# A change to a kernel

A Trainium2 kernel in Tile. Each change is traced through the code before it is run; then its result is given, and at the end why.

## The inputs

From the reference program:

~~~python
kernel_name = 'mk_hybrid_d1_jaxref_r8_64bb93'
~~~

The reference program's inputs, by name, type and shape:

~~~text
L0_attn_a_x: float32 [8, 512, 128]
L0_attn_a_Wq: float32 [128, 128]
L0_attn_a_Wk: float32 [128, 128]
L0_attn_a_Wv: float32 [128, 128]
L0_attn_a_Wb: float32 [16, 128]
L0_attn_a_Wo: float32 [128, 128]
L0_attn_a_conv_q: float32 [128, 4]
L0_attn_a_conv_k: float32 [128, 4]
L0_attn_a_conv_v: float32 [128, 4]
L0_attn_a_o_norm_w: float32 [8]
L0_attn_b_Wq: float32 [128, 128]
L0_attn_b_Wk: float32 [128, 128]
L0_attn_b_Wv: float32 [128, 128]
L0_attn_b_Wo: float32 [128, 128]
L0_attn_b_bo: float32 [128]
L0_ffn_Wg: float32 [128, 8]
L0_ffn_W1: float32 [8, 128, 256]
L0_ffn_W2: float32 [8, 256, 128]
~~~

## The kernel

This version passes the check below. Parts that the changes do not touch are left out, as marked.

~~~python
import math
import re
from contextlib import ExitStack
import concourse.bass as bass
import concourse.tile as tile
from concourse import mybir
from concourse.masks import make_identity
from concourse._compat import with_exitstack
F32 = mybir.dt.float32
BF16 = mybir.dt.bfloat16
I32 = mybir.dt.int32
AF = mybir.ActivationFunctionType
ALU = mybir.AluOpType
AX = mybir.AxisListType
PSUM = bass.MemoryType.PSUM
DRAM = bass.MemoryType.DRAM
P = 128
NH = 16
HD = 8
NB = 8
CH = 64
HB = 4
NE = 8
NF = 256
V1 = HD + 1
TK = 4
SUB = 4
# ... lines 28 to 30 left out
AHEAD_BY = 3
GENERAL = 5
SETS = 3
BUSY = 0.7
TURNED = {"f0": 1, "g0": 1, "f7": 1, "g7": 1}
# ... lines 36 to 56 stand in the diff
X_LANDS = 5.0
SWITCH = 0.3
MODE = 0.14
DEPENDENT = 0.07
# ... lines 61 to 67 stand in the diff
    ("beside",): -5,
    ("ending",): 4,
    ("f", 0): -43, ("f", 1): 17, ("f", 2): -3, ("f", 3): -3, ("f", 4): -3, ("f", 5): 15, ("f", 6): 309, ("f",
# ... lines 71 to 88 left out
def after(engine):
# ... lines 90 to 93 left out
    at = None
# ... lines 95 to 97 left out
        self.state, self.key, self.part, self.steps = state, key, part, steps
        self.on = None
        self.done = self.spawned = 0
class Weaver:
# ... lines 102 to 106 left out
        self.now, self.on, self.lag = 0.0, None, 0.0
# ... lines 108 to 111 left out
    def took(self, engine, us, lag=0.1, table=None, lands=0.0):
        free = self.clock.get(engine, 0.0)
        if engine == "PE":
            if table != self.mode:
                self.mode = table
                free += MODE
        elif table and served(table, self.table) != self.table:
            self.table = served(table, self.table)
            free += 1.3
        start = max(free, self.now + after(engine) if engine == self.on else self.seen())
        start = snapped(start)
        self.clock[engine] = start + us
        step = self.stream.key, self.stream.done
        self.steps.append((engine, us, table, self.waited(engine), step, start))
        self.stream.done += 1
        self.now, self.on, self.lag = start + us + lands, engine, lag
        self.since, self.causes = self.now, [(len(self.steps) - 1, lands, lag, engine)]
    def waited(self, engine=None):
# ... lines 130 to 135 left out
    def overlaps(self, us):
        self.clock["PE"] -= us
        self.now -= us
# ... lines 139 to 151 left out
        for i, us, lag, on in self.causes + [(i, us, 0.0, None) for i, us in causes]:
# ... lines 153 to 156 left out
    def state(self):
        return self.now, self.on, self.lag, self.since, self.causes
    def spawn(self, steps, part=None):
        ended = Event()
        def run():
            yield from steps
            ended.at, ended.causes = self.seen(), self.waited()
        of = self.stream
        self.live.append(Stream(self.state(), (*of.key, of.spawned), part or of.part, run()))
        of.spawned += 1
        return ended
    def run(self):
# ... lines 169 to 180 left out
        while self.live:
# ... lines 182 to 186 left out
            if one.on == "PE" and self.waiting:
                self.waiting(starts[one] - self.clock.get("PE", 0.0))
# ... lines 189 to 205 left out
    def before_end(self):
# ... lines 207 to 214 left out
        while able:
            one = max(able, key=lambda i: (snapped(min(due[i], free[self.steps[i][0]])), self.steps[i][5], i))
            able.remove(one)
            engine, us, _, causes, step, _ = self.steps[one]
# ... lines 219 to 226 left out
class Slots:
    def __init__(self, weaver, pool, shape, key, n, held=None):
        self.weaver, self.pool, self.shape, self.key, self.held = weaver, pool, shape, key, held
# ... lines 230 to 233 left out
    def take(self, name):
        while not self.free:
            yield self.freed
        at, i = min(self.free)
        self.free.remove((at, i))
        self.weaver.joins(at, self.causes[i])
        if self.held:
            t = self.held[i]
        else:
            t = self.pool.tile(self.shape, F32, tag=f"{self.key}{i}", name=f"{self.key}_{name}")
        self.taken[id(t)] = t, i
        return t
    def need(self, n):
        while len(self.free) < n:
            yield self.freed
    def give(self, t):
        _, i = self.taken.pop(id(t))
        self.free.append((self.weaver.seen(), i))
        self.causes[i] = self.freed.causes = self.weaver.waited()
        self.freed.at = self.weaver.seen()
        self.freed = Event()
class Shape:
# ... lines 256 to 264 left out
    def rearrange(self, pattern, **sizes):
        old, new = (
            [part.strip("()").split() for part in re.findall(r"\(.*?\)|\w+", side)]
            for side in pattern.split("->")
        )
        for parts, n in zip(old, self.shape):
            known = math.prod(sizes[p] for p in parts if p in sizes)
            sizes.update({p: n // known for p in parts if p not in sizes})
        return Shape(math.prod(sizes[p] for p in parts) for parts in new)
    def unsqueeze(self, at):
        return Shape(self.shape[:at] + (1,) + self.shape[at:])
    def to_broadcast(self, shape):
        return Shape(shape)
class Quiet:
    def tile(self, shape, *args, **kw):
        return Shape(shape)
# ... lines 281 to 292 left out
        self.weaver, self.engine, self.key = weaver, engine, key
# ... lines 294 to 300 left out
def free_size(ap):
    n = 1
    for d in ap.shape[1:]:
        n *= d
    return n
def duration(key, op, args, kw):
    if op == "dma_start":
        return key, 0.4, 0.0, None, LANDS
    if key == "PE":
        mode = args[0].shape[0], args[2 if op == "matmul" else 1].shape[0]
        mode = None if mode == (P, P) else mode
        if op == "transpose":
            return key, 0.115, 0.2
        return key, max(free_size(args[2]) * 1.68e-3, 0.225), 0.2, mode
    out = args[0] if args else kw["out"]
    n = free_size(out)
    if op == "tensor_reduce":
        n = free_size(args[1])
# ... lines 319 to 330 stand in the diff
        return key, 0.2, 0.0
    return key, 0.12 + n * 1.04e-3, 0.0
@with_exitstack
# ... lines 334 to 336 left out
        weaver = Weaver(chains, {})
# ... lines 338 to 344 left out
        for _ in range(n):
# ... lines 346 to 366 left out
):
    nc = tc.nc
    B, T, D = x.shape
    NCH = T // CH
    ND = NH * HD
    const = ctx.enter_context(tc.tile_pool(name="const", bufs=1))
    dram = ctx.enter_context(tc.tile_pool(name="dram", bufs=2, space=DRAM))
    xp = ctx.enter_context(tc.tile_pool(name="xp", bufs=LEAD + 2))
    work = ctx.enter_context(tc.tile_pool(name="work", bufs=1))
    small = ctx.enter_context(tc.tile_pool(name="small", bufs=1))
    pair = ctx.enter_context(tc.tile_pool(name="pair", bufs=2))
    slots = ctx.enter_context(tc.tile_pool(name="slots", bufs=1))
    ps = ctx.enter_context(tc.tile_pool(name="ps", bufs=1, space=PSUM))
    factors = ps.tile([P, 2, 2, SUB, TK, HD], F32, name="factors")
    spawn = weaver.spawn
    pe = Timed(weaver, nc.tensor, "PE")
# ... lines 383 to 399 left out
    weaver.table = "sqrt"
# ... lines 401 to 408 left out
    ident = const.tile([P, P], F32, name="ident")
# ... lines 410 to 413 left out
    tri = const.tile([P, P], F32, name="tri")
# ... lines 415 to 425 left out
    nc.gpsimd.affine_select(
        out=hmask, in_=hmask, compare_op=ALU.is_ge, fill=0.0, base=HD - 1,
        pattern=[[HD, NH], [0, V1]], channel_multiplier=-1,
    )
    heads = const.tile([P, 32], F32, name="heads")
    nc.gpsimd.memset(heads, 0.0)
    nc.gpsimd.tensor_copy(heads[:, 0:NH], hmask[:, :, HD])
    wbeta = const.tile([P, 32], F32, name="wbeta")
    nc.gpsimd.memset(wbeta, 0.0)
    nc.gpsimd.tensor_copy(wbeta[:, 0:NH], wa[:, 3 * D :])
    rank = const.tile([P, HB, NE], F32, name="rank")
    for e in range(NE):
        nc.vector.memset(rank[:, :, e : e + 1], float(NE - e))
    mhalf = const.tile([P, HB], F32, name="mhalf")
    nc.gpsimd.memset(mhalf, -0.5)
# ... lines 441 to 447 stand in the diff
    nc.gpsimd.memset(late, 0.0)
    halo = const.tile([P, 3, NB, 3], F32, name="halo")
    nc.gpsimd.memset(halo, 0.0)
    sbd = const.tile([P, NB, NH, V1], F32, name="sbd")
# ... lines 452 to 457 stand in the diff
    long_banks = held_in(7 - GENERAL, [P, 512], "y", ps)
    ys = held_in(4, [P, NB, CH], "y")
    narrows = held_in(2, [P, P], "narrow")
    cvs = held_in(2, [P, NB, CH + 3], "cv")
    sts = held_in(3, [P, SUB + 1, HD, HD], "st")
    terms_ = held_in(2, [P, SUB, HD, HD, TK + 1], "terms")
    kts = held_in(2, [P, SUB, HD, TK], "kt")
    pjs = held_in(2, [P, SUB, TK, HD, V1], "pj")
    pos = held_in(1, [P, TK, SUB, HD, HD], "po")
    mns = held_in(1, [P, 4 * D], "mn")
# ... lines 468 to 474 stand in the diff
    hTs = held_in(HIDDEN, [P, HB * P], "hT")
    xns = held_in(LANES + 1, [P, HB, D], "xn")
    ms = [held_in(2, [P, HB, D], f"m{i}") for i in range(SETS)]
    wts = held_in(ROWS, [P, 2 * NF], "wt")
    sets = Slots(weaver, None, None, "set", SETS, list(range(SETS)))
    def loading_later_weights():
        for w, by in ((wb, b_wT), (wob, b_woT), (bob, b_bo.to_broadcast([P, D]))):
# ... lines 482 to 484 left out
        for e in range(NE):
            for to, by in [(slice(0, NF), f_w1[e])] + [
                (slice(NF + f * D, NF + (f + 1) * D), f_w2[e, f * P : (f + 1) * P, :]) for f in range(2)
# ... lines 488 to 493 left out
    def weights_of_taps():
        for s in (1, 2, 0):
            if s == 1:
                weaver.goes_on(WA_LANDS)
            pt = yield from banks.take(f"wa_{s}")
# ... lines 499 to 506 left out
            pt = yield from banks.take(f"wc_{s}")
# ... lines 508 to 515 left out
    def centred(w, n, name):
        pt = yield from banks.take(f"cw_{name}")
# ... lines 518 to 526 left out
    def fire(*key):
        fired(*key).at, fired(*key).causes = weaver.seen(), weaver.waited()
# ... lines 529 to 531 left out
    def layer_norm(xt, name, tag):
        mean = small.tile([P, HB], F32, tag="mean" + tag, name=f"mean_{name}")
        for j in range(HB):
            yield "ACT"
            act.activation(
                squares, xt[:, j, :], AF.Identity, scale=-(float(D) ** -1.5),
                accum_out=mean[:, j : j + 1],
            )
        ss = small.tile([P, HB], F32, tag="ss" + tag, name=f"ss_{name}")
        for j in range(HB):
            yield "ACT"
            act.activation(
                squares, xt[:, j, :], AF.Square, bias=mean[:, j : j + 1], scale=float(D) ** -0.5,
                accum_out=ss[:, j : j + 1],
            )
        rs = small.tile([P, 2, HB], F32, tag="rs" + tag, name=f"rs_{name}")
# ... lines 548 to 554 stand in the diff
        for j in range(HB):
            yield "ACT"
            act.activation(
                xn[:, j, :], xt[:, j, :], AF.Identity, bias=rs[:, 1, j : j + 1],
                scale=rs[:, 0, j : j + 1],
            )
        return xn
    def first_layer_norm(xt):
        seen = small.tile([P, HB, 6], F32, tag="seen", name="seen")
        mv = small.tile([P, HB, 2], F32, tag="mv", name="mv")
        yield "DVE"
        for j in range(HB):
            yield "DVE"
            dve.bn_stats(seen[:, j], xt[:, j, :])
# ... lines 569 to 579 left out
        for j in range(HB):
            yield "DVE"
            dve.tensor_scalar(
                xn[:, j, :], xt[:, j, :], mv[:, j, 0:1], rs[:, j : j + 1], ALU.subtract, ALU.mult
            )
        return xn
    def inverse_deviation(xt, mean, name, tag, rs=None):
        nb = xt.shape[1]
        ss = small.tile([P, HB], F32, tag="ss" + tag, name=f"ss_{name}")[:, 0:nb]
        for j in range(nb):
            yield "ACT"
            act.activation(
                squares, xt[:, j, :], AF.Square, bias=mean[:, j : j + 1], scale=float(D) ** -0.5,
                accum_out=ss[:, j : j + 1],
            )
        if rs is None:
            rs = small.tile([P, HB], F32, tag="rs" + tag, name=f"rs_{name}")[:, 0:nb]
# ... lines 597 to 603 stand in the diff
            pe.matmul(
                out[32 * g : 32 * (g + 1), 0:P], w, src[:, g * P : (g + 1) * P], start=True, stop=True
            )
            if g:
                weaver.overlaps(0.185)
    def halves(out, w, src):
        for g in range(4):
            pe.matmul(
                out[32 * g : 32 * (g + 1), 0:P], w, src[:, g : NB : 4], start=True, stop=True
            )
            if g:
                weaver.overlaps(0.185)
    def transposed(src, dst, name, n=None):
        n = n or src.shape[1]
        pt = yield from banks.take(f"pt_{name}")
# ... lines 619 to 626 left out
    NS = CH // TK
    ready = {}
    def prepare(c):
# ... lines 630 to 633 left out
        xt = xp.tile([P, HB, D], F32, tag="x", name=f"x_{n}")
# ... lines 635 to 641 left out
        xnT = work.tile([P, NB, CH + 3], F32, tag="xnTa", name=f"xnT_{n}")
        pt = yield from banks.take(f"pt_{n}")
# ... lines 644 to 654 left out
        y_of, of = {}, {}
        def taken():
# ... lines 657 to 660 left out
            of["qk"] = pair.tile([P, 2, HD, CH], F32, tag="qk", name=f"qk_{c}", bufs=1)
            of["vv"] = pair.tile([P, HD, CH], F32, tag="vv", name=f"vv_{c}", bufs=1)
            of["be"] = pair.tile([P, CH], F32, tag="be", name=f"be_{c}", bufs=1)
            of["kq"] = pair.tile([P, 2, CH, HD], F32, tag="kq", name=f"kq_{c}", bufs=AHEAD_BY)
# ... lines 665 to 667 left out
            of["nrm"] = pair.tile([P, 2, CH], F32, tag="nrm", name=f"nrm_{c}", bufs=AHEAD_BY)
            of["qks"] = pair.tile([P, TK, NS], F32, tag="qk0", name=f"qk0_{c}", bufs=AHEAD_BY)
# ... lines 670 to 685 left out
        def norms_of(s, y):
# ... lines 687 to 693 left out
            yield "POOL" if CLAMP_ON_POOL else "DVE"
# ... lines 695 to 698 left out
        def near_norms(s, k):
            nrm = of["nrm"]
            flat = of["sq"][s].rearrange("p t d -> p (t d)")
            yield "ACT"
            act.activation(flat, k.rearrange("p d t -> p (d t)"), AF.Square)
            yield "DVE"
            dve.tensor_reduce(nrm[:, s], flat.rearrange("p (d t) -> p t d", d=HD), AX.X, ALU.add)
            weaver.took("DVE", 0.4)
# ... lines 707 to 712 stand in the diff
                yield fired("squared", c, s)
            yield fired("over heads", c, 0)
            pq = pair.tile([P, CH, HD], F32, tag="t80", name=f"pq_{c}", bufs=1)
            flat = pq.rearrange("p t d -> p (t d)")
            by_step = flat.rearrange("p (b i s) -> p b i s", b=NB, i=TK)
            yq, yk = (y_of[s].rearrange("p b (s i) -> p b s i", i=TK) for s in range(2))
            for to, i, j in ((0, 0, 0), (1, 1, 1), (2, 1, 0), (3, 2, 3)):
                yield "POOL"
                pool.tensor_tensor(by_step[:, :, to], yq[:, :, :, i], yk[:, :, :, j], ALU.mult)
                weaver.took("POOL", 0.2)
# ... lines 723 to 827 left out
        def back():
# ... lines 829 to 851 left out
            W = pair.tile([P, CH, 2 * HD], F32, tag="W", name=f"W_{c}", bufs=AHEAD_BY)
# ... lines 853 to 891 left out
        def substituted(W, kn, spare, kk):
            ns = W.shape[1] // TK
# ... lines 894 to 900 left out
            dve.tensor_tensor(pr, W2[:, :, 1, 0:HD], k2[:, :, 0, :], ALU.mult)
            yield "DVE"
            dve.tensor_reduce(kk[:, 0:n2], pr, AX.X, ALU.add)
            yield "DVE"
            dve.tensor_tensor(
                w01, W2[:, :, 0, :], kk[:, 0:n2].unsqueeze(2).to_broadcast([P, n2, 2 * HD]), ALU.mult
            )
            yield "DVE"
            dve.tensor_tensor(W2[:, :, 1, :], W2[:, :, 1, :], w01, ALU.add)
            pr = spare.rearrange("p (s i j) d -> p s i j d", i=2, j=2)
            for i in range(2):
                yield "DVE"
                dve.tensor_tensor(
# ... lines 914 to 919 stand in the diff
            taken = spare.rearrange("p (s i w) d -> p s i (w d)", i=2, w=2)
            for j in range(2):
                yield "DVE"
                dve.tensor_tensor(
                    taken, W4[:, :, j, :].unsqueeze(2).to_broadcast([P, ns, 2, 2 * HD]),
                    kk2[:, :, :, j].unsqueeze(3).to_broadcast([P, ns, 2, 2 * HD]), ALU.mult,
                )
                yield "DVE"
                dve.tensor_tensor(W4[:, :, 2:4, :], W4[:, :, 2:4, :], taken, ALU.add)
        spawn(back())
        yield from all_of([fired("projected", c, i) for i in range(4)])
    def preparing():
        if TAPS_ON_PE:
            spawn(weights_of_taps())
        for c in range(NCH):
# ... lines 935 to 938 left out
            if c == 0:
                spawn(loading_later_weights())
                def centring():
                    yield from centred(wg[:, 0:NE], NE, "wg")
                    yield fired("wb")
                    yield from centred(wb, 3 * D, "wb")
                    for e in range(NE):
                        yield fired("expert", e)
                        yield from centred(resident[e][:, 0:NF], NF, f"w1_{e}")
                        fire("resident", e)
                spawn(centring())
# ... lines 950 to 956 stand in the diff
                yield fired("all ready", 0)
            yield "ACT"
            act.copy(Wk, Wp[:, g * SUB : (g + 1) * SUB, :, 0:HD])
# ... lines 960 to 965 stand in the diff
                kt.rearrange("p s d i -> p s i d"), knp[:, g * SUB : (g + 1) * SUB]
            )
            weaver.took("POOL" if on else "ACT", 0.13)
        return pj, Wk, kt, spawn(values(), ("values",))
    def beside(slot, S):
        yield "ACT"
# ... lines 972 to 977 stand in the diff
            yield ("recur", c)
            yield fired("ready", c)
            if c >= 3:
                yield fired("added", c - 3)
            Wp, knp, qnp, nrm, qk = ready.pop(c)
# ... lines 983 to 988 stand in the diff
                s0 = g * SUB
                st = after
                last = c + 1 == NCH and g + 1 == NS // SUB
                if not last:
                    after = yield from sts.take(f"{c}_{g + 1}")
# ... lines 994 to 1007 stand in the diff
                        S.unsqueeze(1).to_broadcast([P, TK, HD, HD]),
                        Wk[:, s].unsqueeze(2).to_broadcast([P, TK, HD, HD]),
                        ALU.mult,
# ... lines 1011 to 1016 stand in the diff
                        vg[:, s].rearrange("p i m -> p m i").unsqueeze(2)
                        .to_broadcast([P, HD, HD, TK]),
                        kt[:, s].unsqueeze(1).to_broadcast([P, HD, HD, TK]),
                        ALU.mult,
# ... lines 1021 to 1034 stand in the diff
                        weaver.pauses(2.0)
                        if c > 0:
                            yield fired("vn", c - 1)
                        if not vns:
                            vns.append(pair.tile([P, NS, TK, HD], F32, tag="vn", name=f"vn_{c}", bufs=1))
# ... lines 1040 to 1045 stand in the diff
                    po = yield from pos.take(f"{c}_{g}")
                    terms_of = po.rearrange("p j s m d -> p (j s m d)").rearrange(
                        "p (d j s m) -> p d j s m", d=HD, j=TK, s=SUB
                    )
                    def output(i):
                        for j in range(2):
                            yield "POOL"
                            q = qnp[:, s0 : s0 + SUB, 2 * i + j, :]
                            if c in SUMS_ON_PE:
                                pool.tensor_tensor(
                                    terms_of[:, :, 2 * i + j],
                                    st[:, i : i + SUB].rearrange("p s m d -> p d s m"),
                                    q.rearrange("p s d -> p d s").unsqueeze(3)
# ... lines 1059 to 1065 stand in the diff
                                q.unsqueeze(2).to_broadcast([P, SUB, HD, HD]), ALU.mult,
                            )
                        if not (WHOLE_SUMS or c in SUMS_ON_PE):
                            yield "DVE"
                            dve.tensor_reduce(
                                op[:, s0 : s0 + SUB, 2 * i : 2 * i + 2, :].rearrange("p s j m -> p j s m"),
                                po[:, 2 * i : 2 * i + 2], AX.X, ALU.add,
                            )
                    multiplied = [spawn(output(i)) for i in range(2)]
                    yield from all_of(multiplied)
                    sts.give(st)
                    to = op[:, s0 : s0 + SUB].rearrange("p s j m -> p j s m")
                    if c in SUMS_ON_PE:
                        ps_o = yield from banks.take(f"po_{c}_{g}")
                        sums = ps_o[:, 0 : SUB * TK * HD]
                        yield "PE"
                        for d in range(HD):
                            pe.matmul(sums, ident, terms_of[:, d].rearrange("p j s m -> p (j s m)"), start=(d == 0), stop=(d == HD - 1))
                        yield "ACT"
                        act.copy(to, sums.rearrange("p (j s m) -> p j s m", j=TK, s=SUB))
                        banks.give(ps_o)
                    elif WHOLE_SUMS:
                        yield "DVE"
                        dve.tensor_reduce(to, po, AX.X, ALU.add)
# ... lines 1090 to 1095 stand in the diff
    def ending(c, vns, o, op, nrm, qk, summed):
        yield fired("prepared", c)
        by = [qk[:, i].unsqueeze(2).to_broadcast([P, NS, HD]) for i in range(TK)]
        yield from all_of(summed)
        if c > 0:
            yield fired("delta", c - 1)
        vn = vns[0]
        oc = pair.tile([P, NS, TK, HD], F32, tag="so", name=f"oc_{c}", bufs=1)
        dve, on = (pool, "POOL") if c in CORRECTED_ON_POOL else (dve_, "DVE")
        yield on
        dve.tensor_tensor(
            oc[:, :, 0:2, :], vn[:, :, 0:2, :],
            qk[:, 0:2].rearrange("p i s -> p s i").unsqueeze(3).to_broadcast([P, NS, 2, HD]),
# ... lines 1109 to 1130 left out
        act.activation(rms, rms, AF.Sqrt, scale=1.0 / HD)
        yield "DVE"
        dve.reciprocal(rms, rms)
        on = pair.tile([P, HD, CH], F32, tag="so", name=f"on_{c}", bufs=1)
        yield "DVE"
        dve.tensor_tensor(
            on.rearrange("p m t -> p t m"), o, rms.unsqueeze(2).to_broadcast([P, CH, HD]), ALU.mult
        )
        weaver.took("DVE", 0.35)
# ... lines 1140 to 1142 left out
        sco = dram.tile([NB, NH * HD, CH], F32, tag="sco", name=f"sco_{c}")
        yield "SP"
        sp.dma_start(sco.rearrange("b (h m) t -> (b h) m t", m=HD), on)
        oT = work.tile([P, NB, CH], F32, tag="oT", name=f"oT_{c}", bufs=2)
        yield "SP"
# ... lines 1148 to 1161 stand in the diff
            banks.give(pt)
            yield "SP"
            for b in range(nb):
                sp.dma_start(
                    scw[:, b * P : (b + 1) * P], cT[b * NE : (b + 1) * NE]
# ... lines 1167 to 1169 left out
        def expert(e):
            if e < TURNED.get(name[:2], 0):
                taken = yield from m_.take(f"xs_{name}_{e}")
                xs = taken[:, 0:nb]
                yield "POOL"
# ... lines 1175 to 1191 left out
        py = yield from long_banks.take(f"py_{name}")
        summed = None
        for i in range(2 * NE):
# ... lines 1195 to 1218 left out
            summed = spawn(second())
# ... lines 1220 to 1225 left out
        pt = yield from banks.take(f"pty_{name}")
# ... lines 1227 to 1233 left out
    def moe(xt, name, tag):
        nb = xt.shape[1]
        xnT_ = yield from xns.take(f"xnT_{name}")
        xnT = xnT_.rearrange("p b d -> p (b d)")
        yield from transposed(xt, xnT, name)
        own = yield from sets.take(name)
        tag = f"s{own}"
        m_ = ms[own]
# ... lines 1242 to 1265 left out
        def row(key):
            return small.tile([P, HB], F32, tag=key + tag, name=f"{key}_{name}")[:, 0:nb]
# ... lines 1268 to 1295 left out
        def first_of_largest(p, k):
# ... lines 1297 to 1304 left out
            dve.tensor_tensor(marked, marked, rank[:, 0:nb], ALU.mult)
            r = row(f"r{k}")
            yield "DVE"
            dve.tensor_reduce(r, marked, AX.X, ALU.max)
# ... lines 1309 to 1311 left out
        m1 = yield from first_of_largest(lg, 0)
        lg2 = small.tile([P, HB, NE], F32, tag="lg2" + tag, name=f"lg2_{name}")[:, 0:nb]
        yield "DVE"
# ... lines 1315 to 1321 stand in the diff
        dve.tensor_tensor(
            weighed, hots, wk.unsqueeze(3).to_broadcast([P, 2, nb, NE]), ALU.mult
        )
# ... lines 1325 to 1331 stand in the diff
        po = yield from banks.take(f"po_{name}")
        yield "PE"
        whole = name in ADDED_ON_PE
        rows = xt.rearrange("p b d -> p (b d)")
        if whole:
            pe.matmul(po[:, 0 : nb * D], ident, rows, start=True, stop=False)
# ... lines 1338 to 1349 left out
    def attend(c, lo, r, xnT, rk, rq, att):
# ... lines 1351 to 1355 left out
        v1 = yield from vs.take(n)
        mn = yield from mns.take(n)
        queries, keys = (
# ... lines 1359 to 1362 left out
        def project():
# ... lines 1364 to 1382 left out
            for sign in (1, 0):
                for scale, part in zip(scales, parts):
                    yield "ACT"
                    act.activation(
                        mn[:, part] if sign else pp[:, part], pp[:, part], AF.Relu,
                        scale=scale[:, sign : sign + 1],
# ... lines 1389 to 1400 left out
        def elus():
            yield fired("exponentials", n)
            yield "DVE"
            dve.tensor_tensor(ph, pp_of[0], mn, ALU.add)
            banks.give(pp_of[0])
        pp_of = []
        projecting = spawn(project())
        adding = spawn(elus())
        if c == 0:
            yield from all_of([fired("projected", TAPS_ON_PE - 1, s) for s in range(3)])
        kv = yield from kvs.take(n)
        def outer(w):
            yield adding
            yield projecting
            yield "POOL"
# ... lines 1416 to 1455 stand in the diff
                if i == 0:
# ... lines 1457 to 1466 stand in the diff
            for i in range(2):
                pe.transpose(pt[:, i * P : (i + 1) * P], queries[:, i], ident)
# ... lines 1469 to 1475 stand in the diff
        yield from all_of(summed)
        kvs.give(kv)
        dn = yield from dns.take(n)
        if c > 0:
            yield turned
            pS_ = yield from banks.take(f"pS_{n}")
            pS = pS_[:, 0 : 2 * NH * V1].rearrange("p (i h e) -> p i h e", i=2, h=NH)
            yield "PE"
            if c not in ADDED_ON_DVE:
                pe.matmul(
                    pS.rearrange("p i h e -> p (i h e)"), ident, nd.rearrange("p i h e -> p (i h e)"),
# ... lines 1487 to 1499 left out
        sums = nd if c == 0 else pS
# ... lines 1501 to 1516 left out
        def keep():
            if c + 1 < NCH:
                sb = sbd[:, 2 * j : 2 * j + 4].rearrange("p (w i) h e -> p i w (h e)", w=2)
                yield from banks.need(2)
                pus, sums = [], []
# ... lines 1522 to 1526 left out
                on_pe = c > 0 and c not in KEPT_ON_DVE
# ... lines 1528 to 1557 left out
    def linear_attention(c, lo, xt, tag):
        nb = xt.shape[1]
# ... lines 1560 to 1562 left out
        xnT_ = yield from xns.take(f"xnT_{n}")
        xnT = xnT_.rearrange("p b d -> p (b d)")
# ... lines 1565 to 1580 left out
        rk, rq = (
            small.tile([P, 2, HB], F32, tag=key + tag, name=f"{key}_{n}")[:, :, 0:nb]
            for key in ("rk", "rq")
        )
        if on_dve:
            seen = small.tile([P, HB, 6], F32, tag="seen" + tag, name=f"seen_{n}")
            mv = small.tile([P, HB, 2], F32, tag="mv" + tag, name=f"mv_{n}")
            for k in range(nb):
                yield "DVE"
                dve.bn_stats(seen[:, k], xt[:, k])
            for k in range(nb):
                yield "DVE"
                dve.bn_aggr(mv[:, k], seen[:, k])
# ... lines 1594 to 1600 stand in the diff
        pool.tensor_scalar(rk[:, 1], rk[:, 0], -1.0, None, ALU.mult)
        for i in range(2):
            for w in range(2):
# ... lines 1604 to 1606 left out
        yield "POOL"
        pool.tensor_tensor(xt, xt, bob.unsqueeze(1).to_broadcast([P, nb, D]), ALU.add)
        att = yield from xns.take(f"att_{n}")
        fire("att", c, lo)
        yield from all_of([spawn(attend(c, lo, r, xnT, rk, rq, att)) for r in range(nb // 2)])
        pt = yield from banks.take(f"pt_t_{n}")
        yield "PE"
        by_half = pt.rearrange("p (r w i t) -> p r i w t", w=2, i=2, t=CH)
        for at in range(nb):
# ... lines 1616 to 1636 left out
    def of_rows(c, lo, nb, tag):
        n = f"{c}" if nb == HB else f"{c}_{lo}"
        part = c + lo / HB
        xt = xts[c][:, lo : lo + nb]
# ... lines 1641 to 1651 left out
    def keep_busy(gap):
        if gap < 0.6 or not banks.free or weaver.clock.get("PE", 0.0) < WA_LANDS:
            return
        at, i = min(banks.free)
        gap -= max(0.0, at - weaver.clock.get("PE", 0.0))
        n = int(BUSY * gap / 0.22)
        if n > 0:
            banks.free.remove((at, i))
            pt = ps.tile([P, 4, P], F32, tag=f"s{i}", name="busy")
# ... lines 1661 to 1669 left out
    weaver.waiting = keep_busy
# ... lines 1671 to 1677 left out
def kernel(**inputs):
# ... lines 1679 to 1700 left out
    for name, v in laid.items():
        v = _np.ascontiguousarray(v)
        arrays[f"in_{name}_dram"] = v
        args.append(nc.dram_tensor(f"in_{name}_dram", v.shape, _mybir.dt.from_np(v.dtype), kind="ExternalInput").ap())
    for i, (shape, dtype) in enumerate(_OUTS):
        dt = _mybir.dt.from_np(_np.dtype(dtype))
        args.append(nc.dram_tensor(f"out_{i}_dram", shape, dt, kind="ExternalOutput").ap())
# ... lines 1708 to 1711 left out
~~~

## The check

Each version is built for the chip and then run in the instruction-level simulator with its race detector on. The run must end, and the outputs must be finite and agree with the reference within bounds. A version can fail by a data race, a semaphore race, a deadlock, NaN or inf, wrong values, a read of memory that it has not written, or a refusal by the build. The simulator fills memory that was never written with NaN and refuses most reads of bytes that still belong to an earlier tile. Tile gives a tile its slot at its first write; tiles of one tag take their slots in the order in which the code first writes them, while other ready work may be reordered; a deadlock over slots is found when the kernel is built.

## Change 1, to the kernel above

~~~diff
--- before.py
+++ after.py
@@ -36,21 +36,21 @@
 QUERIES_ON_POOL = ()
 ELU_ON_POOL = ()
 CORRECTED_ON_POOL = tuple(range(8))
-TAPS_ON_PE = 4
-SUMS_ON_PE = ()
+TAPS_ON_PE = 5
+SUMS_ON_PE = (0,1,2)
 WHOLE_SUMS = True
 CLAMP_ON_POOL = True
 ADDED_ON_PE = ()
-ADDED_ON_DVE = ()
-QUERIES_ON_POOL = ()
+ADDED_ON_DVE = (4,5,6,7)
+STATES_ON_PE = ()
 KEYS_ON_POOL = ()
 BURST = NE - 3
-NEAR_NORMS = ()
-DIRECT = ()
-STATS_ON_DVE = ()
+NEAR_NORMS = (5,6,7)
+DIRECT = (0,1)
+STATS_ON_DVE = (3,4,5,6,7)
 PREPARED_ON_POOL = ()
 HIDDEN = 3
-KEPT_ON_DVE = ()
+KEPT_ON_DVE = (4,5,6)
 AHEAD_OF = 0
 PLANS = 4
 LANDS = 3.4
@@ -61,7 +61,7 @@
 PENALTY = True
 WA_LANDS = 3.4
 SLICES = (0, 4, 16)
-ROOTS_SOON = (0, 1, 2)
+ROOTS_SOON = (0,1,2,3,4,5,6,7)
 PASSES = ((1, 0.0, {}), (1, 0.1, {}))
 FAVOURED = {
     ("b", 0): 365, ("b", 3): 20, ("b", 4): 25, ("b", 5): -8, ("b", 6): -10, ("b", 7): -22, ("b", 7.5): 10,
@@ -319,12 +319,14 @@
     if key == "ACT":
         table = TABLE_OF.get(args[2]) if op == "activation" else None
         scale = args[2] if op == "mul" else kw.get("scale", 1.0)
-        more = (0.19 if "bias" in kw else 0.0) + (0.0 if isinstance(scale, float) else 0.08)
+        more = (0.1 if "bias" in kw else 0.0) + (0.0 if isinstance(scale, float) else 0.06)
         return key, 0.2 + more + n * 0.76e-3, 0.1, table
     if key == "POOL" and ALU.pow in args:
-        return key, 1.05, 0.1
+        return key, 0.4 + n * 0.16, 0.1
     if key == "POOL":
-        return key, 0.2 + n * (1.72e-3 if n > 512 else 2.1e-3), 0.1
+        if op == "tensor_copy":
+            return key, 0.16 + n * 1.3e-3, 0.1
+        return key, 0.18 + n * (1.73e-3 if n > 512 else 2.15e-3), 0.1
     if op == "reciprocal":
         return key, 0.11 + n * 6.5e-3, 0.0
     if op == "bn_stats":
@@ -441,7 +443,7 @@
     signs = const.tile([P, 2, HB], F32, name="signs")
     for k in range(2):
         nc.gpsimd.memset(signs[:, k], k - 0.5)
-    kv_ = const.tile([P, 2, NH, V1, HD], F32, name="kv")
+    kv_ = const.tile([P, 2, NH, HD, HD], F32, name="kv")
     taps = kv_.rearrange("p w h e d -> p (w h e d)")[:, 0 : 12 * D].rearrange("p (s k d) -> p s k d", s=3, k=4)
     wc = [taps[:, s] for s in range(3)]
     late = const.tile([P, NB, 3], F32, name="late")
@@ -452,6 +454,9 @@
     v1s = [const.tile([P, 2, NH, V1], F32, name=f"v1_{i}") for i in range(2)]
     for i in range(2):
         nc.gpsimd.memset(v1s[i], 1.0)
+    cbs = [const.tile([P, P], F32, name=f"cb_{i}") for i in range(SETS)]
+    for i in range(SETS):
+        nc.gpsimd.memset(cbs[i], 0.0)
     def held_in(n, shape, key, pool_=slots):
         return Slots(weaver, pool_, shape, key, n)
     banks = held_in(GENERAL, [P, 512], "s", ps)
@@ -468,7 +473,7 @@
     phs = held_in(2, [P, 4 * D], "ph")
     vs = Slots(weaver, None, None, "v", 2, v1s)
     kvs = Slots(weaver, None, None, "kv", 1, [kv_])
-    qss = held_in(1, [P, 2, 6 * V1 * HD], "qs")
+    qss = held_in(1, [P, 2, NH // 2 * HD * HD], "qs")
     qTs = held_in(1, [P, 2, P], "qT")
     nds = held_in(1, [P, 2, NH, V1], "nd")
     dns = held_in(1, [P, 2, NH], "dn")
@@ -548,7 +553,6 @@
         yield "POOL"
         pool.tensor_scalar(rs[:, 0], ss, LN_EPS, None, ALU.add)
         pool.tensor_tensor(rs[:, 0], rs[:, 0], mhalf, ALU.pow)
-        weaver.took("POOL", 0.8)
         pool.tensor_scalar(rs[:, 1], mean, float(D) ** 0.5, None, ALU.mult)
         pool.tensor_tensor(rs[:, 1], rs[:, 1], rs[:, 0], ALU.mult)
         xn = work.tile([P, HB, D], F32, tag="xn" + tag, name=f"xn_{name}")
@@ -597,7 +601,6 @@
         yield "POOL"
         pool.tensor_scalar(rs, ss, LN_EPS, None, ALU.add)
         pool.tensor_tensor(rs, rs, mhalf[:, 0:nb], ALU.pow)
-        weaver.took("POOL", 0.8)
         return rs
     def narrow(out, w, src, n):
         for g in range(n):
@@ -707,6 +710,7 @@
             fire("over heads", c, s)
             yield "DVE"
             dve.tensor_scalar(nrm[:, s], nrm[:, s], ATT_A_EPS * ATT_A_EPS, None, ALU.max)
+            weaver.took("DVE", 0.3)
             fire("norms", c, s)
         def q_by_k():
             for s in range(2):
@@ -914,6 +918,7 @@
                     pr[:, :, i], k4[:, :, 0:2, :],
                     W4[:, :, 2 + i, 0:HD].unsqueeze(2).to_broadcast([P, ns, 2, HD]), ALU.mult,
                 )
+                weaver.took("DVE", 0.4 * ns / NS)
             kk2 = kk.rearrange("p (s i j) -> p s i j", i=2, j=2)
             yield "DVE"
             dve.tensor_reduce(kk2, pr, AX.X, ALU.add)
@@ -950,7 +955,9 @@
     oTs = {}
     def projections(c, g, Wp, knp):
         pj = yield from pjs.take(f"{c}_{g}")
-        kt = yield from kts.take(f"{c}_{g}")
+        kt = None
+        if c not in STATES_ON_PE:
+            kt = yield from kts.take(f"{c}_{g}")
         Wk = factors[:, g % 2, 0]
         def values():
             if (g + 1) * SUB > SLICES[1] and c == 0:
@@ -960,6 +967,8 @@
             yield "ACT"
             act.copy(pj[:, :, :, :, HD], Wp[:, g * SUB : (g + 1) * SUB, :, HD:])
             weaver.took("ACT", 0.13)
+            if c in STATES_ON_PE:
+                return
             on = c in KEYS_ON_POOL
             yield "POOL" if on else "ACT"
             (pool.tensor_copy if on else act.copy)(
@@ -972,6 +981,7 @@
         act.copy(slot, S)
         weaver.took("ACT", 0.06)
     def recurring():
+        held = state = None
         after = yield from sts.take("0_0")
         nc.vector.memset(after[:, 0], 0.0)
         for c in range(NCH):
@@ -983,6 +993,9 @@
             vns = []
             o = pair.tile([P, CH, HD], F32, tag="o", name=f"o_{c}")
             op = o.rearrange("p (s i) m -> p s i m", i=TK)
+            on_pe = c in STATES_ON_PE
+            if on_pe and held is None:
+                held = yield from banks.take("states")
             summed = []
             next_pj, next_Wk, next_kt, next_values = yield from projections(c, 0, Wp, knp)
             for g in range(NS // SUB):
@@ -994,14 +1007,22 @@
                 pj = next_pj
                 yield next_values
                 Wk, kt = next_Wk, next_kt
-                vg = factors[:, g % 2, 1].rearrange("p s i m -> p s (i m)")
-                vg = vg.rearrange("p s (m i) -> p s i m", i=TK)
+                vg = factors[:, g % 2, 1]
+                if not on_pe:
+                    vg = vg.rearrange("p s i m -> p s (i m)").rearrange("p s (m i) -> p s i m", i=TK)
                 terms = yield from terms_.take(f"{c}_{g}")
                 if g + 1 < NS // SUB:
                     next_pj, next_Wk, next_kt, next_values = yield from projections(c, g + 1, Wp, knp)
                 for s in range(SUB):
                     S = st[:, s]
-                    placed = spawn(beside(terms[:, s, :, :, TK], S), ("beside",))
+                    if on_pe:
+                        if state is None:
+                            state = held[:, 0 : HD * HD].rearrange("p (m d) -> p m d", m=HD)
+                            placed = None
+                        else:
+                            S = state
+                    else:
+                        placed = spawn(beside(terms[:, s, :, :, TK], S), ("beside",))
                     yield "DVE"
                     dve.tensor_tensor(
                         pj[:, s, :, :, 0:HD],
@@ -1011,6 +1032,26 @@
                     )
                     yield "DVE"
                     dve.tensor_reduce(vg[:, s], pj[:, s], AX.X, ALU.add)
+                    to = st[:, s + 1] if s + 1 < SUB or last else after[:, 0]
+                    if on_pe:
+                        by_key = terms[:, s].rearrange("p m d i -> p (m d i)")[:, 0 : TK * HD * HD]
+                        yield "DVE"
+                        dve.tensor_tensor(
+                            by_key.rearrange("p (i m d) -> p i m d", i=TK, m=HD),
+                            vg[:, s].unsqueeze(3).to_broadcast([P, TK, HD, HD]),
+                            knp[:, s0 + s].unsqueeze(2).to_broadcast([P, TK, HD, HD]),
+                            ALU.mult,
+                        )
+                        if placed:
+                            yield placed
+                        yield "PE"
+                        for i in range(TK):
+                            pe.matmul(
+                                held[:, 0 : HD * HD], ident, by_key[:, i * HD * HD : (i + 1) * HD * HD],
+                                start=(placed is None and i == 0), stop=(i == TK - 1),
+                            )
+                        placed = spawn(beside(to, state), ("beside",))
+                        continue
                     yield "DVE"
                     dve.tensor_tensor(
                         terms[:, s, :, :, 0:TK],
@@ -1021,14 +1062,14 @@
                     )
                     yield placed
                     yield "DVE"
-                    to = st[:, s + 1] if s + 1 < SUB or last else after[:, 0]
-                    yield "DVE"
                     dve.tensor_reduce(to, terms[:, s], AX.X, ALU.add)
                 terms_.give(terms)
-                kts.give(kt)
+                if not on_pe:
+                    kts.give(kt)
                 pjs.give(pj)
+                placed_last = placed if on_pe else None
                 def outputs(
-                    st=st, c=c, g=g, s0=s0, op=op, qnp=qnp, vns=vns, vg=vg,
+                    reached=placed_last, st=st, c=c, g=g, s0=s0, op=op, qnp=qnp, vns=vns, vg=vg,
                     copied=None if last else after
                 ):
                     def keep():
@@ -1040,6 +1081,8 @@
                         yield "ACT"
                         act.copy(vns[0][:, s0 : s0 + SUB], vg)
                     kept = spawn(keep())
+                    if reached:
+                        yield reached
                     if copied is not None:
                         yield "POOL"
                         pool.tensor_copy(st[:, SUB], copied[:, 0])
@@ -1059,7 +1102,7 @@
                                     .to_broadcast([P, HD, SUB, HD]),
                                     ALU.mult,
                                 )
-                                weaver.took("POOL", 0.3)
+                                weaver.took("POOL", 0.08)
                                 continue
                             pool.tensor_tensor(
                                 po[:, 2 * i + j], st[:, i : i + SUB],
@@ -1090,6 +1133,9 @@
                     pos.give(po)
                     yield kept
                 summed.append(spawn(outputs(), ("outputs",)))
+            if on_pe and c + 1 not in STATES_ON_PE:
+                yield placed
+                banks.give(held)
             fire("recurred", c)
             fire("tail", c)
             spawn(ending(c, vns, o, op, nrm, qk, summed), ("ending",))
@@ -1148,14 +1194,14 @@
         sp.dma_start(oT, sco.rearrange("b c t -> c b t"))
         oTs[c] = oT.rearrange("p (j i) t -> p j (i t)", i=2)
         fire("delta", c)
-    def all_experts(xt, xnT, cb, name, m_):
+    def all_experts(xt, xnT, cb, cb_, name, m_):
         nb = xt.shape[1]
         scaled = {}
         scw = dram.tile([NE, HB * P], F32, tag="scw", name=f"scw_{name}")
         def spread():
             pt = yield from banks.take(f"pw_{name}")
             yield "PE"
-            pe.transpose(pt[0 : nb * NE, 0:P], cb.rearrange("p b e -> p (b e)"), ident)
+            pe.transpose(pt[:, 0:P], cb_, ident)
             cT = small.tile([HB * NE, P], F32, tag="cT", name=f"cT_{name}", bufs=2)[0 : nb * NE]
             yield "ACT"
             act.copy(cT, pt[0 : nb * NE, 0:P])
@@ -1315,7 +1361,8 @@
         dve.scalar_tensor_tensor(lg2, hots[:, 0], -3.0e38, lg, ALU.mult, ALU.add)
         yield from first_of_largest(lg2, 1)
         yield scales["weights"]
-        cb = small.tile([P, HB, NE], F32, tag="base" + tag, name=f"cb_{name}")[:, 0:nb]
+        cb_ = cbs[own]
+        cb = cb_[:, 0 : nb * NE].rearrange("p (b e) -> p b e", b=nb)
         yield "DVE"
         weighed = near(2, nb, NE)
         yield "DVE"
@@ -1325,7 +1372,7 @@
         yield "DVE"
         dve.tensor_reduce(cb, weighed.rearrange("p k b e -> p b e k"), AX.X, ALU.add)
         long_banks.give(pl)
-        yield from all_experts(xt, xnT_, cb, name, m_)
+        yield from all_experts(xt, xnT_, cb, cb_, name, m_)
         sets.give(own)
     def add_projected(xt, lhsT, w, name):
         nb = xt.shape[1]
@@ -1416,40 +1463,47 @@
             pool.tensor_tensor(
                 kv[:, w],
                 keys[:, w].rearrange("p (h d) -> p h d", d=HD).unsqueeze(2)
-                .to_broadcast([P, NH, V1, HD]),
-                v1[:, w].unsqueeze(3).to_broadcast([P, NH, V1, HD]),
+                .to_broadcast([P, NH, HD, HD]),
+                v1[:, w, :, 0:HD].unsqueeze(3).to_broadcast([P, NH, HD, HD]),
                 ALU.mult,
             )
         yield from all_of([spawn(outer(w)) for w in range(2)])
         mns.give(mn)
         kvf = kv.rearrange("p w h e d -> p w (h e d)")
         nd = yield from nds.take(n)
-        def by_q(lo, hi):
-            nh = hi - lo
-            m = nh * V1 * HD
-            yield from banks.need(2)
+        def prefixes(to, i, w, src):
+            of = slice(i * CH, (i + 1) * CH)
+            pe.matmul(to[w * CH : (w + 1) * CH], tri[of, of], src[of, w], start=True, stop=True)
+            if i or w:
+                weaver.overlaps(max(1.68e-3 * free_size(to), 0.225) - 0.01)
+        def by_q(half):
+            nh = NH // 2
+            lo, m = half * nh, nh * HD * HD
+            yield from banks.need(3 - half)
             pcs = []
             for i in range(2):
-                pc = yield from banks.take(f"pc_{n}_{lo}_{i}")
+                pc = yield from banks.take(f"pc_{n}_{half}_{i}")
                 pcs.append(pc)
+            if not half:
+                pk = yield from banks.take(f"pk_{n}")
+                sums_of_keys.append(pk)
             yield "PE"
             for i in range(2):
-                of = slice(i * CH, (i + 1) * CH)
                 for w in range(2):
-                    pe.matmul(
-                        pcs[i][w * CH : (w + 1) * CH, 0:m], tri[of, of],
-                        kvf[of, w, lo * V1 * HD : hi * V1 * HD], start=True, stop=True,
-                    )
-                    if i or w:
-                        weaver.overlaps(1.68e-3 * m - 0.01)
-            qs = yield from qss.take(f"{n}_{lo}")
+                    prefixes(pcs[i], i, w, kvf[:, :, half * m : (half + 1) * m])
+            if not half:
+                for i in range(2):
+                    for w in range(2):
+                        prefixes(pk[:, i * D : (i + 1) * D], i, w, keys)
+                summing = spawn(denominators())
+            qs = yield from qss.take(f"{n}_{half}")
             for i in range(2):
                 yield "DVE"
                 dve.tensor_tensor(
-                    qs[:, i, 0:m].rearrange("p (h e d) -> p h e d", h=nh, e=V1),
-                    pcs[i][:, 0:m].rearrange("p (h e d) -> p h e d", h=nh, e=V1),
-                    queries[:, i, lo * HD : hi * HD].rearrange("p (h d) -> p h d", d=HD).unsqueeze(2)
-                    .to_broadcast([P, nh, V1, HD]),
+                    qs[:, i].rearrange("p (h e d) -> p h e d", h=nh, e=HD),
+                    pcs[i].rearrange("p (h e d) -> p h e d", h=nh, e=HD),
+                    queries[:, i, lo * HD : (lo + nh) * HD].rearrange("p (h d) -> p h d", d=HD).unsqueeze(2)
+                    .to_broadcast([P, nh, HD, HD]),
                     ALU.mult,
                 )
                 banks.give(pcs[i])
@@ -1457,10 +1511,21 @@
                     weaver.moves(-DEPENDENT)
             yield "DVE"
             dve.tensor_reduce(
-                nd[:, :, lo:hi].rearrange("p i h e -> p i (h e)"),
-                qs[:, :, 0:m].rearrange("p i (m d) -> p i m d", d=HD), AX.X, ALU.add,
+                nd[:, :, lo : lo + nh, 0:HD], qs.rearrange("p i (h e d) -> p i h e d", h=nh, e=HD), AX.X, ALU.add
             )
             qss.give(qs)
+            if not half:
+                yield summing
+        def denominators():
+            pk = sums_of_keys[0][:, 0 : 2 * D].rearrange("p (i h) -> p i h", i=2)
+            yield "DVE"
+            dve.tensor_tensor(pk, pk, queries, ALU.mult)
+            yield "DVE"
+            dve.tensor_reduce(
+                nd[:, :, :, HD], pk.rearrange("p i (h d) -> p i h d", d=HD), AX.X, ALU.add
+            )
+            banks.give(sums_of_keys[0])
+        sums_of_keys = []
         def turn():
             pt = yield from banks.take(f"pt_q_{n}")
             yield "PE"
@@ -1469,7 +1534,7 @@
             yield "ACT"
             act.copy(qT, pt[:, 0 : 2 * P].rearrange("p (i t) -> p i t", i=2))
             banks.give(pt)
-        summed = [spawn(by_q(lo, hi)) for lo, hi in ((0, 6), (6, 11), (11, 16))]
+        summed = [spawn(by_q(half)) for half in range(2)]
         if c > 0:
             qT = yield from qTs.take(n)
             turned = spawn(turn())
@@ -1594,7 +1659,6 @@
             yield "POOL"
             pool.tensor_scalar(rk[:, 0], mv[:, 0:nb, 1], LN_EPS, None, ALU.add)
             pool.tensor_tensor(rk[:, 0], rk[:, 0], mhalf[:, 0:nb], ALU.pow)
-            weaver.took("POOL", 0.8)
         else:
             yield from inverse_deviation(xt, mean, n, tag, rk[:, 0])
         yield "POOL"
~~~

### Trace

1. Hunks in order.
 - Constants: `TAPS_ON_PE = 5`, `SUMS_ON_PE = (0,1,2)`, `ADDED_ON_DVE`, `STATES_ON_PE = ()`, `NEAR_NORMS`, `DIRECT`, `STATS_ON_DVE`, `KEPT_ON_DVE`, `ROOTS_SOON`. The second `QUERIES_ON_POOL` goes.
 - `duration` and several `weaver.took` lines: planned times.
 - `kv_` becomes [P,2,16,8,8]; three `cbs` of [P,128] appear; `qs` becomes [P,2,512].
 - `projections`/`recurring`: an `on_pe` path with a `held` bank, a moved `to`, a `reached` argument.
 - `all_experts`/`moe`: `cb` becomes a view of `cbs[own]`; a 128-column transpose into `pt`.
 - `attend`: `outer` writes 8 value columns; `by_q` runs twice; `prefixes`, `pk`, `denominators` are new; `nd[..., HD]` gets a separate writer.

2. Constants and names. Is `QUERIES_ON_POOL` still defined? Yes, `QUERIES_ON_POOL = ()` stands above `ELU_ON_POOL`. `STATES_ON_PE` is empty, so `on_pe` is False for every c from 0 to 7. Then `held`, `state` and the identity accumulation never run, `placed_last` is None and `if reached:` is skipped.

3. The recurrence off the PE path. For g=0, `vg` is still `factors[:, 0, 1]` through both rearranges; s=0 spawns `placed`, multiplies, reduces, yields `placed` and reduces into `to`. For s=0, `to = st[:, 1]`; for s=3 it is `after[:, 0]`, but in the last group of the last chunk `st[:, 4]`. The index is the old one, computed earlier. `kts.take` and `kts.give` are both still made. The recurrence keeps its values.

4. `SUMS_ON_PE` for c=0,1,2. `po` holds 4·4·8·8 = 1024 floats, viewed as d=8 by j·s·m=128. `output(i)` writes `terms_of[:, :, 2 * i + j]` for j=0,1, so i=0,1 covers all four j. Eight matmuls with `ident` go to `ps_o[:, 0:128]`, start only at d=0, stop at d=7: one accumulation group in its own bank. `act.copy(to, ...)` puts it into `op`. Who writes `terms_of` before the PE reads it? Both `output` streams, joined by `all_of(multiplied)`.

5. `TAPS_ON_PE = 5`. `taps` aliases `kv_`: 12·128 = 1536 floats of the new 2·16·64 = 2048, so the view fits. `attend(0)` waits for `fired("projected", TAPS_ON_PE - 1, s)`, now chunk 4, before it takes `kvs`. Can chunk 4 be projected without chunk 0's attention? `recurring` waits for `added` only from c=3, so chunks 0 to 2 recur freely and three-deep tags can be released. The depth `LEAD + 2` of `xp` and the gate in `preparing` are left out; no cycle follows from printed lines.

6. `cbs`. Three tiles are zeroed, and `sets` hands out own=0..2 exclusively. `cb` covers columns 0 to nb·8−1; the rest are zeros or older finite values. The transpose writes `pt[:, 0:P]`, and only `pt[0 : nb * NE, 0:P]` is copied. No unwritten byte is read.

7. Space. `kv_` loses 256 floats (1024 bytes), `qs` gains 160 (640), `cbs` adds 1536: about 1.1 KiB more for these three. The total cannot be formed. PSUM stays at 5 + 2 + 1 banks, `factors` being 512 floats.

8. `by_q` values. half=0 takes `kvf[..., 0:512]`, half=1 takes 512:1024, each one full bank per i. The reduction writes `nd[:, :, 0:8, 0:8]`, then heads 8 to 15. `denominators` writes `nd[:, :, :, HD]`, all 16 heads: the prefix of `keys` times `queries`, summed over d, which equals the old ones column. `pk` is the only PSUM input beside SBUF `queries`, which the PSUM page of the Trainium skill permits. All `nd` columns are written before `all_of(summed)` ends.

9. Bank waits in `by_q`. half 0 needs 3 of 5 banks, half 1 needs 2. `qss` has one slot, and its holder already has its `pc` banks, so it can finish without another. `denominators` takes none. `kvs` has one slot, so one `attend` is in this phase. No slot cycle appears here.

10. PE placement in the old layout and for `pcs`. `of` is rows 0 to 63 for i=0 and 64 to 127 for i=1, so i selects the row tile. Output partitions are w·64 to w·64+63, so w selects the column tile. `pcs[0]` receives only row tile 0 and `pcs[1]` only row tile 64. Each bank sees one row tile, and different column tiles use different quadrants.

11. The same question for `pk`. The loop calls `prefixes(pk[:, i * D : (i + 1) * D], i, w, keys)`. Trip (0,0): rows 0–63, partitions 0–63, columns 0–127, bytes 0–511. Trip (0,1): rows 0–63, partitions 64–127. Trip (1,0): rows 64–127, partitions 0–63, columns 128–255, bytes 512–1023. Trip (1,1): rows 64–127, partitions 64–127. `pk` is one [P,512] tile, one 2 KiB bank. Trips (0,0) and (1,0) write quadrants 0 and 1 of it from different row tiles; (0,1) and (1,1) do so in quadrants 2 and 3.

12. Does anything order them? All four follow a single `yield "PE"`, with no wait between. Disjoint columns do not help: the PSUM page of the Trainium skill says different row tiles may not access one bank at once, and that collisions go by bank and quadrant. Queue order does not help either: its TensorE page has matmuls in distinct row groups running concurrently, about 4 ns apart, while 128 columns take over 50 ns. In-order completion does not prevent overlap. Both are instructions of one engine, and the Tile description excepts exactly this case from its bank ordering. The `weaver.overlaps` call even plans on the overlap.

13. Weighing. `pk` is reached in the first `attend` and in every later one, on any schedule. The hidden buffer depth in step 5 is only possible trouble. The other places close. The forecast is a PSUM bank conflict between the unordered row-tile writes into `pk`, reported as a race.

Verdict before the run: it fails with a data race (chance of passing: 27 in 100).

### Result

The version failed with a data race.

~~~text
PsumBankConflict: PSUM bank conflict (core 0): PE WRITE(s_pk_b0_0_2536) and the earlier PE WRITE(s_pk_b0_0_2536) both use PSUM bank 3, partitions 0-31, and nothing orders them: the earlier instruction is PE instruction #807 and engine PE is only synchronized with PE instructions through #794. PSUM collision: two Tensor Engine matmuls from different row tiles (stationary operands at SBUF partitions 0 and 64, tiling mode 64x64) write the same PSUM bank quadrant (partitions 0-63 and 0-63) without ordering. The PE array runs different row tiles of one tiling mode concurrently; on trn2 this is NRT error 1004 (PSUM_COLLISION) at 4 or more fp32 columns per matmul and silently wrong sums at 1-2 columns.
Prior Instruction I-2541 :  PE Matmult wait:S[DVE_49]>=459 out=[dt.float32@s_pk_b0_0_2536_set:[[512, 64], [1, 128]]] in=[dt.float32@ph_b0_0_2274_set+256:[[512, 64], [1, 128]], dt.float32@tri_114_set:[[128, 64], [1, 64]]] start_tensor_calc=True stop_tensor_calc=True tile_size=(64, 64) tile_position=(0, 0) 
Current Instruction I-2543 :  PE Matmult out=[dt.float32@s_pk_b0_0_2536_set+128:[[512, 64], [1, 128]]] in=[dt.float32@ph_b0_0_2274_set+33024:[[512, 64], [1, 128]], dt.float32@tri_114_set+8256:[[128, 64], [1, 64]]] start_tensor_calc=True stop_tensor_calc=True tile_size=(64, 64) tile_position=(64, 0) 
~~~

## Trying a fix

Steps 11 and 12 found it: PE instruction #807 is trip (0,0) into `pk` (`out=` offset 0, tile position (0, 0)); I-2543 is trip (1,0) (`+128`, position (64, 0)). A repair can give each row tile of the key sums its own bank.

~~~diff
--- before.py
+++ after.py
@@ -1480,21 +1480,17 @@
             nh = NH // 2
             lo, m = half * nh, nh * HD * HD
-            yield from banks.need(3 - half)
+            yield from banks.need(3)
             pcs = []
             for i in range(2):
                 pc = yield from banks.take(f"pc_{n}_{half}_{i}")
                 pcs.append(pc)
-            if not half:
-                pk = yield from banks.take(f"pk_{n}")
-                sums_of_keys.append(pk)
+            pk = yield from banks.take(f"pk_{n}_{half}")
             yield "PE"
             for i in range(2):
                 for w in range(2):
                     prefixes(pcs[i], i, w, kvf[:, :, half * m : (half + 1) * m])
-            if not half:
-                for i in range(2):
-                    for w in range(2):
-                        prefixes(pk[:, i * D : (i + 1) * D], i, w, keys)
-                summing = spawn(denominators())
+            for w in range(2):
+                prefixes(pk[:, 0:D], half, w, keys)
+            summing = spawn(denominators(half, pk))
             qs = yield from qss.take(f"{n}_{half}")
             for i in range(2):
@@ -1515,16 +1511,14 @@
             )
             qss.give(qs)
-            if not half:
-                yield summing
-        def denominators():
-            pk = sums_of_keys[0][:, 0 : 2 * D].rearrange("p (i h) -> p i h", i=2)
-            yield "DVE"
-            dve.tensor_tensor(pk, pk, queries, ALU.mult)
+            yield summing
+        def denominators(i, bank):
+            pk = bank[:, 0:D]
+            yield "DVE"
+            dve.tensor_tensor(pk, pk, queries[:, i], ALU.mult)
             yield "DVE"
             dve.tensor_reduce(
-                nd[:, :, :, HD], pk.rearrange("p i (h d) -> p i h d", d=HD), AX.X, ALU.add
+                nd[:, i, :, HD], pk.rearrange("p (h d) -> p h d", d=HD), AX.X, ALU.add
             )
-            banks.give(sums_of_keys[0])
-        sums_of_keys = []
+            banks.give(bank)
         def turn():
             pt = yield from banks.take(f"pt_q_{n}")
~~~

Each half now takes its own `pk` and sends one row tile to it, so its two matmuls differ only in column tile and quadrant. Together both halves write all of `nd[:, :, :, HD]`. Each needs 3 of 5 banks; one half waits for the other, which can finish alone. PSUM and SBUF totals stay the same. The remaining risks are a changed schedule and faults in `TAPS_ON_PE = 5` or `SUMS_ON_PE` that the first stop hid. Chance of passing: 80 in 100.

The patched version gave wrong values.

~~~text
output 0 (8, 512, 128): relative error 3.331e-02 (under 2e-2 is asked for); farthest at (3, 0, 77): 0.06643915176391602 for 1.3651481866836548
~~~

### A second try, on top of the first

The race is gone, and wrong values that it hid now show. (3, 0, 77) is token 0 of chunk 0: its state is zero, so its output rests on `vn`. `keep` copies `vg` into `vn` on ACT in its own stream, after `weaver.pauses(2.0)`. But `vg` is `factors[:, g % 2, 1]`, so group 2 writes group 0's bytes again. `sts.take` only waits until an older group has called `sts.give(st)`, which comes before `yield kept`. If the copy is issued after that write, it reads group 2's values; Tile keeps that order and nothing races. `SUMS_ON_PE` for chunk 0 and the new planned times likely moved the copy that far. The next write must wait for the copy two groups back, across chunks too.

~~~diff
--- before.py
+++ after.py
@@ -1014,4 +1014,8 @@
                 if g + 1 < NS // SUB:
                     next_pj, next_Wk, next_kt, next_values = yield from projections(c, g + 1, Wp, knp)
+                if g > 1:
+                    yield fired("vg copied", c, g - 2)
+                elif c > 0:
+                    yield fired("vg copied", c - 1, g + NS // SUB - 2)
                 for s in range(SUB):
                     S = st[:, s]
@@ -1081,4 +1085,5 @@
                         yield "ACT"
                         act.copy(vns[0][:, s0 : s0 + SUB], vg)
+                        fire("vg copied", c, g)
                     kept = spawn(keep())
                     if reached:
~~~

The reductions into a half of `factors` are now issued after the copy that reads its earlier values, so `vn` keeps each group's own. For c above 0 that copy waits for `vn` of the chunk before, which `ending` likely releases without needing later groups, so no cycle shows in printed lines. No space is added. The weight against is that the wrong token may instead come from a left-out `DIRECT` path, and the order cannot be recounted from printed lines. Chance of passing: 62 in 100.

The patched version passed the check.

The second try differs from the first only in the waits for the `vg` copy, so its pass supports that cause without showing the old order (the patched version was not run on a chip). It cures both faults. The first try changed the plan as well, so no run shows whether change 1 itself issued the copy late. A bank for each row tile was one repair of the first fault and not the only one: a wait between the two row tiles in one bank would also order them. The halves' six banks no longer fit in five together, so one half waits until the other has given at least one back. The copy from `copied[:, 0]` has no such wait in a printed line either, but each `sts.take` makes a new tile, so the risk there is one of slots and not of reading a later group's values.

## Why change 1 failed

The PSUM page of the Trainium skill decides the first fault: different row tiles may not write one quadrant of a bank at once, and within one tile Tile adds no order beyond the queue's between two TensorE accesses to a bank. Before the change the ones column gave the denominators through `pcs[i]`, one row tile per bank.

For `vg` the rule is that Tile keeps conflicting accesses in program order and supplies no missing order between streams. Only the planned order protected that copy before.

The bank fault is real on a chip: the PSUM page measured error 1004 at 4 or more fp32 columns, and this pair has 128.

The trace in hindsight. The forecast was right about the first stop. Steps 11 and 12 decided it: step 11 laid out the four trips with partitions and bytes, and step 12 showed that neither disjoint columns nor queue order separates (0,0) from (1,0).

The trace missed the second fault. Step 3 follows `vg` through the recurrence and stops before `keep`, which copies it later in a stream of its own. Step 13's "The other places close" is therefore false: with the bank conflict mended, the values were still wrong.

Step 7's sum is incomplete: it leaves out the `base` tile that the change drops from `small`, 128 bytes for each of its three tags.

Step 5 rested on left-out lines (`LEAD`, the gate in `preparing`) and said so. The patched version passed with `TAPS_ON_PE = 5` and `SUMS_ON_PE = (0,1,2)` kept, so neither led to a deadlock or to wrong values in that run.

To carry over. When a change packs several partial-array matmuls into one PSUM tile, list for each its stationary start partition, tiling mode, output quadrants and bank: two row tiles of one tiling mode in one bank quadrant need a wait or an explicit drain between them, or a bank each, whatever their columns. Where streams decide the program order, also check that each read of a reused buffer is issued before its next write.
